# A change to a kernel

A Trainium2 kernel in raw Bass. Each change is traced through the code before it is run; then its result is given, and at the end why.

## The inputs

The reference program's inputs, by name, type and shape:

~~~text
x: float32 [4, 512, 256]
ctx_1024: float32 [4, 64, 256]
L0_xattn_Wv: float32 [256, 256]
L0_xattn_Wk: float32 [256, 256]
L0_xattn_Wq: float32 [256, 256]
L0_xattn_Wo: float32 [256, 256]
L0_xattn_bo: float32 [256]
L0_ffn_router_w: float32 [256, 8]
L0_ffn_router_b: float32 [8]
L0_ffn_w1: float32 [8, 256, 512]
L0_ffn_b1: float32 [8, 512]
L0_ffn_w2: float32 [8, 512, 256]
L0_ffn_b2: float32 [8, 256]
L0_ffn_sw1: float32 [2, 256, 512]
L0_ffn_sb1: float32 [2, 512]
L0_ffn_sw2: float32 [2, 512, 256]
L0_ffn_sb2: float32 [2, 256]
~~~

## The kernel

This version passes the check below. Parts that the changes do not touch are left out, as marked.

~~~python
import numpy as np
import concourse.bass as bass
from concourse import mybir
from contextlib import ExitStack
F32 = mybir.dt.float32
F32R = mybir.dt.float32r
BF16 = mybir.dt.bfloat16
I32 = mybir.dt.int32
U32 = mybir.dt.uint32
ALU = mybir.AluOpType
ACT = mybir.ActivationFunctionType
AX = mybir.AxisListType
P = 128
B, S, D = 4, 512, 256
TOK = B * S
NT = TOK // P
TPB = S // P
L = 64
NH, HD = 16, 16
C = D // P
NJ = NH // 2
RT = 2
HPR = 4
CT = 32
NE, NSH, HF = 8, 2, 512
HC = HF // P
EPS = 1e-5
QT_TOK = 2 * P
NPAIR = NT // 2
W1C, WPE = C * HF, C * HF + HC * D
PIECE = 512
PPE = WPE // PIECE
GRP = 512
NG = TOK // GRP
TPG = GRP // P
CHUNKS = NG * NSH * HC
CPG = NSH * HC
FIRST_CHUNK = NT
ROW = D + 4
PT_TOK = 2 * P
CAP = TOK + P
FILL_ROW = NE * CAP
XG_ROWS = FILL_ROW + 2 * P
NXB = 8
NW = 4
TILES = (2 * TOK + NE * (P - 1)) // P
SINGLES = NE + 1
PAIRS = (TILES - SINGLES) // 2
SLOTS = SINGLES + PAIRS
SPILL = SINGLES + 1
NPR = 4
PIECES = [(e, k) for e in range(NE) for k in range(PPE)]
HALF_T, HALF_G = NT // 2, NG // 2
NYB, NX, NB = 6, 3, 3
SPLIT_X = {5: 1, 10: 2, 18: 3}
HIGHS = {2: 2, 3: 2, 4: 2, 6: 2, 7: 1, 8: 2, 9: 2, 11: 2, 12: 2, 13: 2, 14: 1, 19: 2, 20: 2, 23: 2, 24: 2, 27: 2, 28: 2}
LOWS = {5: 1, 6: 2, 7: 2, 10: 1, 11: 1, 14: 2, 15: 2, 16: 1, 17: 1, 18: 1, 19: 2, 20: 2, 21: 2, 22: 2, 23: 2, 24: 1, 25: 1, 26: 2, 28: 2, 29: 2}
# ... lines 58 to 61 left out
    mask8 = lay("mask8", [P, 8])
    maskK = lay("maskK", [P, HPR])
# ... lines 64 to 72 left out
    mx, sm, inv = lay("mx", [P, 2, NH]), lay("sm", [P, 2, NH]), lay("inv", [P, 2, NH])
# ... lines 74 to 89 left out
def routing_tables(lay):
    gT = lay("gT", [P, NG, P])
    oh, ohs = lay("oh", [P, 2, NT, NE]), lay("ohs", [P, NT, NE], BF16)
    rk, pk = lay("rk", [P, NT, NE]), lay("pk", [P, 2, NT, NE])
    past, past_odd = lay("past", [1, 2, NE, SPILL + PAIRS]), lay("past_odd", [1, 2, NE, SINGLES])
    at, at_odd, move = lay("at", [1, 4, SPILL + PAIRS]), lay("at_odd", [1, 3, SINGLES]), lay("move", [1, 2, SINGLES])
    return (gT, oh, ohs, rk, pk, past, past_odd, at, at_odd, move)
def words_of(t):
    return int(np.prod(t.shape[1:])) if t.dtype != BF16 else int(np.prod(t.shape[1:])) // 2
def program(nc, ios, keep, scratch):
# ... lines 100 to 102 left out
    with ExitStack() as es:
        def sb(name, shape, dt=F32):
            return es.enter_context(nc.sbuf_tensor(name, shape, dt))
        def sem(name):
            return es.enter_context(nc.semaphore(name))
        (WkT, WvT, ctxT, Wq, WqT, xTs, sb2_bc, Kbd, Vbd, QT, Pr, PT, OT, WoT, bo_bc, rows, x2T, routing) = over
        sb("xres_rest", [P, NT * D - NXB * D])
        with ExitStack() as later:
            s_free = later.enter_context(nc.sbuf_tensor("s_free", [P, NSH, WPE], F32))
        s_hi = sb("s_hi", [P, NSH, WPE], F32R)
        with ExitStack() as brief:
            sraw = brief.enter_context(nc.sbuf_tensor("sraw", [P, NSH, WPE], F32))
        s_lo = sb("s_lo", [P, NSH, WPE], F32R)
        xt_hi = sb("xt_hi", [P, 2, C, GRP], F32R)
        xt_lo = sb("xt_lo", [P, 2, C, GRP], F32R)
# ... lines 118 to 121 left out
        sbh = sb("sbh", [P, D])
        (rb_bc, rws, mean_w, mask8, maskK, maskV, tri, ones, iota8, ebase, ids, st1, mv1, ve1, rs1, st2, mv2, ve2, nm2, rs2, nmr, mx, sm, inv, gates,
         top, topi, topf, gap, slotf, counts, filler, idle, pair_f, offs_f, odd_f, ntf, nti, cum, onef, odds, step_f, first_f, base_f,
         fill_f, fill_i, gT, oh, ohs, rk, pk, past, past_odd, at, at_odd, move) = routing
        half = sb("half", [P, 1])
        warm = sb("warm", [P, 1])
        eps, minus = sb("eps", [P, 1]), sb("minus", [P, 1])
        b1c = sb("b1c", [P, 2, HC])
        opened, passed = sb("opened", [1, 2]), sb("passed", [1, 2, 1])
        lean, slots = sb("lean", [P, NT]), sb("slots", [P, 2, NT], I32)
        psS = es.enter_context(nc.psum_tensor("psS", [P, 2, RT, 512], F32))
        psP = es.enter_context(nc.psum_tensor("psP", [P, 2, 512], F32))
        psA = es.enter_context(nc.psum_tensor("psA", [P, 512], F32))
        psD = es.enter_context(nc.psum_tensor("psD", [P, 512], F32))
        h_bank = [psS[:, 0, i] for i in range(2)]
        y_bank = [psS[:, 1, i, 0:D] for i in range(2)] + [psP[:, i, 0:D] for i in range(2)]
        xt_bank = [psA, psD]
        gate_bank = [psS[:, 1, 0], psD[:, :]]
        gate_rows = [psS[:, 1, 1], psA[:, :]]
        hT_bank = [psS[:, 1, i] for i in range(2)]
        res_bank = [psP[:, i, 0:D] for i in range(2)]
        x_hi = xt_hi[:, 0].rearrange("p c n -> p (c n)")[:, 0:NX * D].rearrange("p (x c n) -> p x c n", x=NX, c=C)
# ... lines 144 to 152 left out
        w1_lo = [xt_lo[:, 0].rearrange("p c n -> p (c n)"), h_lo[:].rearrange("p i n -> p (i n)")]
        hp_bank = [[psS[:, i, k // 2, k % 2 * PT_TOK:(k % 2 + 1) * PT_TOK] for k in range(HC)] for i in range(2)]
        gp = sraw[:, 0].rearrange("p (i c n) -> p i c n", i=2, c=HC)
        hp_hi = s_hi[:, 1].rearrange("p (i c n) -> p i c n", i=2, c=HC)
# ... lines 157 to 160 left out
        consts, masks, fillers = sem("consts"), sem("masks"), sem("fillers")
# ... lines 162 to 165 left out
        scores_done, max_done, shift_done, exp_done = sem("scores_done"), sem("max_done"), sem("shift_done"), sem("exp_done")
# ... lines 167 to 175 left out
        route, gap_done, lean_done, ohs_ready, ranks_psum, slots_ready = sem("route"), sem("gap_done"), sem("lean_done"), sem("ohs_ready"), sem("ranks_psum"), sem("slots_ready")
# ... lines 177 to 183 left out
        hid_psum, hpre_done, ht_psum, hb_done = sem("hid_psum"), sem("hpre_done"), sem("ht_psum"), sem("hb_done")
        g3_done, h3hi_done, h3lo_done, res_psum, y_done = sem("g3_done"), sem("h3hi_done"), sem("h3lo_done"), sem("res_psum"), sem("y_done")
        wb2_done = sem("wb2_done")
        hp_psum, hphi_done, gp_done, hplo_done, b1c_done = sem("hp_psum"), sem("hphi_done"), sem("gp_done"), sem("hplo_done"), sem("b1c_done")
        w1_done = sem("w1_done")
        block = es.enter_context(nc.Block(no_gpsimd_drain=True))
        stats_at = [TPB, TPB + 1, TPB + 3, TPB + 5, TPB + 7] + list(range(TPB + 8, NT + 1))
        def stats_of(s):
            return range(*stats_at[s:s + 2]) if s + 1 < len(stats_at) else ()
        def heads(t):
            return t.rearrange("p r (h k) -> p (r h) k", k=L)
        def w_cols(t, k):
            return t[:, k * PIECE:(k + 1) * PIECE]
        def rows_at(s):
            return range(s - 7, NT) if s == NT + 5 else range(max(s - 7, 0), s - 6) if s < NT + 5 else ()
        def x2T_at(s):
            return range(s - 8, NT) if s == NT + 6 else range(max(s - 8, 0), s - 7) if s < NT + 6 else ()
        def four(t):
            return t.rearrange("p (c n) -> p c n", c=HC)
        def pieces(table, n):
            first = sum(k for m, k in table.items() if m < n)
            return range(first, first + table.get(n, 0))
        def slot_of(n):
            return n if n < SINGLES else SINGLES + (n - SINGLES) // 2
        def slot_loaded(s):
            return xg_in[s % NXB], 32 * (s // NXB + 1)
        def row(t):
            return rows[t // HALF_T][:, t % HALF_T]
        def x2T_of(t, n=1):
            first = t % HALF_T * P
            return x2T[t // HALF_T][:, :, first:first + n * P]
        @block.sync
        def _(sp):
# ... lines 217 to 234 left out
            def expert(e, half):
                sp.dma_start(wraw[e][:, half * W1C:(half + 1) * W1C], w[e, :, half * W1C:(half + 1) * W1C]).then_inc(w_in[e][half], 16)
            def store(q):
                sp.wait_ge(acc_done, TPG * (q + 1))
                sp.dma_start(out[q * GRP:(q + 1) * GRP, :].rearrange("(t p) d -> p t d", p=P), xres[:, TPG * q:TPG * (q + 1)]).then_inc(acc_stored, 16)
            sp.wait_ge(qt_sb, NPAIR)
            sp.wait_ge(sbh_done, 2)
            sp.wait_ge(v_done, 4)
            sp.wait_ge(k_done, HPR)
            for e in (0, 1):
                for half in range(2):
# ... lines 246 to 293 left out
        def _(pool):
            pool.memset(mean_w[:], 1.0 / D).then_inc(masks, 1)
            pool.memset(mask8[:], float(HD) ** -0.5).then_inc(masks, 1)
            pool.memset(maskV[:], 1.0).then_inc(masks, 1)
            pool.memset(half[:], -0.5).then_inc(masks, 1)
            pool.memset(eps[:], EPS).then_inc(masks, 1)
            pool.memset(minus[:], -1.0).then_inc(masks, 1)
            pool.wait_ge(masks, 6)
            pool.affine_select(out=mask8[:], in_=mask8[:], compare_op=ALU.is_ge, fill=0.0, base=0,
                               pattern=[[-HD, 8]], channel_multiplier=1).then_inc(masks, 1)
            pool.affine_select(out=maskV[:, 0:1], in_=maskV[:, 0:1], compare_op=ALU.is_ge, fill=0.0, base=L - 1,
                               pattern=[[0, 1]], channel_multiplier=-1).then_inc(masks, 1)
            pool.affine_select(out=maskV[:, 1:2], in_=maskV[:, 1:2], compare_op=ALU.is_ge, fill=0.0, base=-L,
                               pattern=[[0, 1]], channel_multiplier=1).then_inc(masks, 1)
            pool.wait_ge(masks, 9)
            pool.affine_select(out=mask8[:], in_=mask8[:], compare_op=ALU.is_ge, fill=0.0, base=HD - 1,
                               pattern=[[HD, 8]], channel_multiplier=-1).then_inc(masks, 1)
            pool.wait_ge(masks, 10)
            pool.tensor_tensor(out=maskK[:], in0=mask8[:, 0:HPR], in1=mask8[:, HPR:2 * HPR], op=ALU.add).then_inc(masks, 1)
            pool.memset(ident[:], 0.0).then_inc(consts, 1)
            pool.wait_ge(consts, 1)
            pool.affine_select(out=ident[:], in_=ident[:], compare_op=ALU.not_equal, fill=1.0, base=0,
                               pattern=[[-1, P]], channel_multiplier=1).then_inc(consts, 1)
            def rstd1(b):
                pool.wait_ge(mv1_done, TPB * (b + 1))
                pool.tensor_tensor(out=ve1[:, b * TPB:(b + 1) * TPB], in0=mv1[:, b * TPB:(b + 1) * TPB, 1], in1=eps[:].to_broadcast([P, TPB]),
                                   op=ALU.add).then_inc(ve1_done, 1)
                pool.wait_ge(ve1_done, b + 1)
                pool.tensor_tensor(out=rs1[:, b * TPB:(b + 1) * TPB], in0=ve1[:, b * TPB:(b + 1) * TPB],
                                   in1=half[:].to_broadcast([P, TPB]), op=ALU.pow).then_inc(rs1_done, 1)
            def add_bias(t):
                pool.wait_ge(st1_done, t + 1)
                pool.tensor_tensor(out=xres[:, t], in0=xres[:, t], in1=bo_bc[:], op=ALU.add).then_inc(xbo_done, 1)
            def constants():
                pool.memset(tri[:], 0.0).then_inc(consts, 1)
# ... lines 329 to 334 left out
                pool.iota(iota8[:], pattern=[[1, NE]], base=0, channel_multiplier=0,
                          allow_small_or_imprecise_dtypes=True).then_inc(consts, 1)
                pool.iota(ebase[:], pattern=[[CAP, NE]], base=0, channel_multiplier=0,
                          allow_small_or_imprecise_dtypes=True).then_inc(consts, 1)
                exact = dict(channel_multiplier=0, allow_small_or_imprecise_dtypes=True)
                last = (TILES - 1) // 2
# ... lines 341 to 358 left out
            def fill_unused(k):
                if k == 0:
                    pool.wait_ge(consts, 24)
                if k < 2:
                    unused = xg_d[FILL_ROW + k * P:FILL_ROW + (k + 1) * P, :]
                    pool.dma_start(unused[:, 0:D], filler[:, 0:D]).then_inc(fillers, 16)
                    pool.dma_start(unused[:, D:ROW], idle[:, k]).then_inc(fillers, 16)
                else:
                    pool.dma_start(out[TOK + (k - 2) * P:TOK + (k - 1) * P, :], filler[:, 0:D]).then_inc(fillers, 16)
# ... lines 368 to 372 left out
            def shared_low(k):
                pool.wait_ge(s_hi_done, k + 1)
                s, c = k // PPE, slice(k % PPE * PIECE, (k % PPE + 1) * PIECE)
                pool.tensor_tensor(out=s_lo[:, s, c], in0=sraw[:, s, c], in1=s_hi[:, s, c].bitcast(F32), op=ALU.subtract).then_inc(s_lo_done, 1)
            def weigh(h, sign):
                pool.tensor_scalar(out=rows[h][:, :, D + 1], in0=lean[:, h * HALF_T:(h + 1) * HALF_T], scalar1=sign, scalar2=0.5,
                                   op0=ALU.mult, op1=ALU.add).then_inc(weights_done, 1)
            def scatter(k, t):
                pool.indirect_dma_start(xg_d, bass.IndirectOffsetOnAxis(ap=slots[:, k, t:t + 1], axis=0),
                                        row(t), None).then_inc(scattered[t // HALF_T][k], 16)
            for s in range(NT + 10):
                if s in (3, 5, 9):
                    rstd1((s + 3) // 4)
                if s % 2 == 0 and 5 <= s - 1 < NT + 5:
                    t = s - 6
                    pool.wait_ge(mv2_done, t + 2)
                    pool.tensor_tensor(out=ve2[:, t:t + 2], in0=mv2[:, t:t + 2, 1], in1=eps[:].to_broadcast([P, 2]), op=ALU.add).then_inc(ve2_done, 1)
                    pool.tensor_tensor(out=nm2[:, t:t + 2], in0=mv2[:, t:t + 2, 0], in1=minus[:].to_broadcast([P, 2]), op=ALU.mult).then_inc(ve2_done, 1)
                    pool.wait_ge(ve2_done, t + 2)
                    pool.tensor_tensor(out=rs2[:, t:t + 2], in0=ve2[:, t:t + 2], in1=half[:].to_broadcast([P, 2]), op=ALU.pow).then_inc(pow2_done, 1)
                    pool.wait_ge(pow2_done, t // 2 + 1)
                    pool.tensor_tensor(out=nmr[:, t:t + 2], in0=nm2[:, t:t + 2], in1=rs2[:, t:t + 2], op=ALU.mult).then_inc(rs2_done, 1)
# ... lines 395 to 397 left out
                if s == 8:
                    pool.wait_ge(ld_small, 16 * 4)
                    pool.tensor_tensor(out=sbh[:], in0=sb2_bc[:, 0], in1=sb2_bc[:, 1], op=ALU.add).then_inc(sbh_done, 1)
                    pool.wait_ge(sbh_done, 1)
                    pool.tensor_scalar(out=sbh[:], in0=sbh[:], scalar1=1.0 / NSH, scalar2=None, op0=ALU.mult).then_inc(sbh_done, 1)
# ... lines 403 to 437 left out
            for e in range(NE):
                pool.tensor_tensor(out=b2_bc[:, e], in0=b2_bc[:, e], in1=sbh[:], op=ALU.add).then_inc(b2_done, 1)
            pool.wait_ge(tabs_ready, 3)
            pool.wait_ge(acc_stored, 16 * NG)
            pool.memset(opened[:], 0.0).then_inc(in_turn, 1)
            pool.wait_ge(in_turn, 1)
            def scatter_add(n):
                pool.wait_ge(y_done, n + 1)
                pool.indirect_dma_start(out, bass.IndirectOffsetOnAxis(ap=meta[:, n, 0:1].bitcast(U32), axis=0),
                                        y[:, n % NYB], None, compute_op=ALU.add).then_inc(y_out[n % NW], 16)
            def landed(n):
                pool.wait_ge(y_out[n % NW], 16 * (n // NW + 1))
# ... lines 450 to 453 left out
            for j in range(PAIRS):
# ... lines 455 to 457 left out
                for k, turn in enumerate(turns):
                    pool.wait_ge(y_out[(n - k - 1) % NW], turn)
                pool.tensor_tensor(out=passed[:, j % 2], in0=opened[:, 0:1], in1=opened[:, 1:2], op=ALU.add).then_inc(in_turn, 1)
                pool.wait_ge(in_turn, j + 2)
                landed(n - 3)
# ... lines 463 to 468 left out
        def _(act):
            A = nc.scalar
            A.dma_start(ctxT[:], ctxT_in).then_inc(ld_ctx, 16)
            A.dma_start(xres[:, 0:TPB], x[:, 0:TPB]).then_inc(ld_x[0], 16)
            act.wait_ge(masks, 6)
            A.activation(warm[:], half[:], ACT.Exp)
            def queries(p):
                act.wait_ge(qt_psum, p + 1)
                if p >= 2:
                    act.wait_ge(scores_done, 2 * (p - 1))
                A.activation(QT[:, p % 2], psD[:, :].rearrange("p (f n) -> p f n", f=C), ACT.Copy).then_inc(qt_sb, 1)
            for u, (bank, ready, done) in enumerate(((psD, q0_psum, q0_sb), (psA, qt_psum, qt_sb))):
                act.wait_ge(ready, 1)
                A.activation(QT[:, 0, :, u * P:(u + 1) * P], bank[:, 0:D].rearrange("p (f n) -> p f n", f=C), ACT.Copy).then_inc(done, 1)
            act.wait_ge(k0_done, 1)
            act.wait_ge(masks, 11)
            kt = psP[:, 0].rearrange("p (f b k) -> p f b k", f=C, k=L)
            for h in range(HPR):
                A.activation(Kbd[:, :, 1:B, h], kt[:, :, 1:B], ACT.Copy, scale=maskK[:, h:h + 1]).then_inc(k_done, 1)
            queries(1)
            def value_copies(i, bank):
                act.wait_ge(v_psum, i + 1)
                for j in range(2):
                    v = bank.rearrange("p (b h d) -> p (b h) d", b=2, d=2 * HD)[:, :, j * HD:(j + 1) * HD]
                    o = Vbd[:, 2 * i:2 * i + 2].rearrange("p b (h d) -> p (b h) d", d=2 * HD)[:, :, j * HD:(j + 1) * HD]
                    A.activation(o, v, ACT.Copy, scale=maskV[:, j:j + 1]).then_inc(v_done, 1)
            def shared_high(k):
                s, c = k // PPE, slice(k % PPE * PIECE, (k % PPE + 1) * PIECE)
                if k % PPE == 0:
                    act.wait_ge(ld_s[s], 16)
                A.activation(s_hi[:, s, c], sraw[:, s, c], ACT.Copy).then_inc(s_hi_done, 1)
            def x_high(q):
                act.wait_ge(x2t_sb, TPG * (q + 1))
                if q >= 2:
                    act.wait_ge(h_psum, CPG * (q - 1))
                A.activation(xt_hi[:, q % 2], x2T_of(TPG * q, TPG), ACT.Copy).then_inc(xhi_done, 1)
            def high(i):
                e, k = PIECES[i]
                act.wait_ge(w_in[e][k // 2], 16)
                if e == 5 and k == 0:
                    act.wait_ge(fill_out, 16 * NE)
                    act.wait_ge(fillers, 16 * 7)
                A.activation(w_cols(w_hi[:, e], k), w_cols(wraw[e], k), ACT.Copy).then_inc(hi_done[e], 1)
            def tile_high(t):
                act.wait_ge(xt_psum, t + 1)
                if t >= NX:
                    act.wait_ge(hid_psum, t - NX + 1)
                else:
                    act.wait_ge(h_psum, CHUNKS - CPG)
                A.activation(x_hi[:, t % NX], xt_bank[t % 2][:, 0:D].rearrange("p (c n) -> p c n", c=C), ACT.Copy).then_inc(x3hi_done, 1)
            for s in range(FIRST_CHUNK + CHUNKS):
# ... lines 520 to 531 left out
                if s < NT:
                    if s % TPB == 0:
                        act.wait_ge(rs1_done, s // TPB + 1)
                    act.wait_ge(shift_done, s + 1)
                    A.activation(Pr[:, s % NPR], Pr[:, s % NPR], ACT.Exp, scale=rs1[:, s:s + 1]).then_inc(exp_done, 1)
                if s == 1:
                    value_copies(0, psA[:, :])
# ... lines 539 to 542 left out
                if 2 <= s < NT + 2:
                    t = s - 2
                    act.wait_ge(pt_psum, t + 1)
                    if t >= 2:
                        act.wait_ge(ot_psum, t - 1)
                    A.activation(PT[:, t % 2].rearrange("p (a j) n -> p a (j n)", a=2), psP[:], ACT.Copy).then_inc(pt_sb, 1)
                if 3 <= s < 3 + NSH * PPE:
                    shared_high(s - 3)
# ... lines 551 to 580 left out
            def pair_high(i):
                act.wait_ge(xt_psum, SINGLES + i + 1)
                if i >= 2:
                    act.wait_ge(hp_psum, 2 * (i - 1))
                else:
                    act.wait_ge(h_psum, CHUNKS)
                A.activation(xp_hi[:, i % 2], xt_bank[(SINGLES + i) % 2][:, :], ACT.Copy).then_inc(x3hi_done, 1)
            def pair_bias(i):
                e = act.value_load(slot_tab[0:1, SLOTS + SINGLES + i:SLOTS + SINGLES + i + 1], min_val=0, max_val=NE - 1)
                A.activation(b1c[:, i % 2], b1T[:, bass.ds(e, 1), :].squeeze(1), ACT.Copy).then_inc(b1c_done, 1)
            def weighted_bias(n, e):
                sem_in, count = slot_loaded(slot_of(n))
                act.wait_ge(sem_in, count)
                if n == 0:
                    act.wait_ge(b2_done, NE)
                if n == 1:
                    act.wait_ge(acc_stored, 16 * NG)
                if n >= NB:
                    act.wait_ge(y_done, n - NB + 1)
                A.activation(wb2[n % NB], b2_bc[:, bass.ds(e, 1), :].squeeze(1), ACT.Copy,
                             scale=meta[:, n, 1:2]).then_inc(wb2_done, 1)
# ... lines 602 to 655 left out
        def _(dve):
            V = nc.vector
            def stats(t):
                if t % TPB == 0:
                    dve.wait_ge(ld_x[t // TPB], 16)
                V.bn_stats(st1[:, t], xres[:, t]).then_inc(st1_done, 1)
            def aggregate(t):
                dve.wait_ge(st1_done, t + 1)
                V.bn_aggr(mv1[:, t], st1[:, t]).then_inc(mv1_done, 1)
            dve.wait_ge(mean_psum, 1)
            V.tensor_tensor(out=WqT[:], in0=Wq[:], in1=psA[:, 0:D].unsqueeze(1).to_broadcast([P, C, D]), op=ALU.subtract).then_inc(wq_done, 1)
            dve.wait_ge(k_psum, 1)
            dve.wait_ge(masks, 11)
            V.tensor_tensor(out=Kbd[:, :, 0], in0=psP[:, 0].rearrange("p (f b k) -> p f b k", f=C, k=L)[:, :, 0].unsqueeze(2).to_broadcast([P, C, HPR, L]),
                            in1=maskK[:].unsqueeze(1).unsqueeze(3).to_broadcast([P, C, HPR, L]), op=ALU.mult).then_inc(k0_done, 1)
            for t in range(TPB):
                stats(t)
            for t in range(TPB):
                aggregate(t)
            routed = [0]
            def chain(ins):
                routed[0] += 1
                ins.then_inc(route, 1)
                dve.wait_ge(route, routed[0])
            def x_low(q):
                dve.wait_ge(xhi_done, q + 1)
                if q >= 2:
                    dve.wait_ge(h_psum, CPG * (q - 1))
                V.tensor_tensor(out=xt_lo[:, q % 2], in0=x2T_of(TPG * q, TPG), in1=xt_hi[:, q % 2].bitcast(F32),
                                op=ALU.subtract).then_inc(xlo_done, 1)
            def output(q):
                dve.wait_ge(x1_done, TPG * (q + 1))
                dve.wait_ge(rows_done, TPG * (q + 1))
                dve.wait_ge(y_psum, CPG * (q + 1))
                for u in range(TPG):
                    V.scalar_tensor_tensor(out=xres[:, TPG * q + u], in0=y_bank[u], scalar=1.0 / NSH, in1=xres[:, TPG * q + u],
                                           op0=ALU.mult, op1=ALU.add).then_inc(acc_done, 1)
            def low(i):
                e, k = PIECES[i]
                dve.wait_ge(hi_done[e], k + 1)
                V.tensor_tensor(out=w_cols(w_lo[:, e], k), in0=w_cols(wraw[e], k), in1=w_cols(w_hi[:, e], k).bitcast(F32),
                                op=ALU.subtract).then_inc(lo_done, 1)
            def choose(h):
                dve.wait_ge(gates_psum, h + 1)
                own = slice(h * HALF_T, (h + 1) * HALF_T)
                V.tensor_tensor(out=gates[:, own], in0=gate_rows[h][:, 0:HALF_T * CT].rearrange("p (t e) -> p t e", e=CT)[:, :, 0:NE],
                                in1=rb_bc[:].unsqueeze(1).to_broadcast([P, HALF_T, NE]), op=ALU.add).then_inc(gates_read, 1)
                dve.wait_ge(gates_read, h + 1)
                for t in range(h * HALF_T, (h + 1) * HALF_T):
                    ins = V.max(out=top[:, t], in_=gates[:, t])
                chain(ins)
            def indices(h):
                own = slice(h * HALF_T, (h + 1) * HALF_T)
                for t in range(h * HALF_T, (h + 1) * HALF_T):
                    ins = V.max_index(out=topi[:, t], in_max=top[:, t], in_values=gates[:, t])
                chain(ins)
                V.tensor_tensor(out=gap[:, own], in0=top[:, own, 1], in1=top[:, own, 0], op=ALU.subtract).then_inc(gap_done, 1)
                chain(V.tensor_copy(topf[:, :, own].rearrange("p k t -> p t k"), topi[:, own, 0:2]))
            def one_hot(h):
                own = slice(h * HALF_T, (h + 1) * HALF_T)
                for k in range(2):
                    ins = V.tensor_tensor(out=oh[:, k, own], in0=iota8[:].unsqueeze(1).to_broadcast([P, HALF_T, NE]),
                                          in1=topf[:, k, own].unsqueeze(2).to_broadcast([P, HALF_T, NE]), op=ALU.is_equal)
                chain(ins)
                V.tensor_tensor(out=ohs[:, own], in0=oh[:, 0, own], in1=oh[:, 1, own], op=ALU.add).then_inc(ohs_ready, 1)
            def place(h):
                own = slice(h * HALF_T, (h + 1) * HALF_T)
                dve.wait_ge(ranks_psum, h + 1)
                if h == 1:
                    V.tensor_copy(counts[:], psD[0:1, NT * NE:(NT + 1) * NE])
                chain(V.tensor_tensor(out=rk[:, own], in0=psD[:, h * HALF_T * NE:(h + 1) * HALF_T * NE].rearrange("p (t e) -> p t e", e=NE),
                                      in1=ebase[:].unsqueeze(1).to_broadcast([P, HALF_T, NE]), op=ALU.add))
                for k in range(2):
                    ins = V.tensor_tensor(out=pk[:, k, own], in0=oh[:, k, own], in1=rk[:, own], op=ALU.mult)
                chain(ins)
                chain(V.reduce_sum(slotf[:, :, own], pk[:, :, own], axis=AX.X))
                V.tensor_copy(slots[:, :, own], slotf[:, :, own]).then_inc(slots_ready, 1)
            def tables_of_experts():
                chain(V.tensor_scalar(out=nti[:, 0], in0=counts[0:1, :], scalar1=float(P - 1), scalar2=None, op0=ALU.add))
# ... lines 735 to 748 left out
            def tables_of_pairs():
# ... lines 750 to 762 left out
                V.scalar_tensor_tensor(out=first_f[:], in0=at[:, 3, SPILL:], scalar=0.0, in1=past[:, 0, NE - 1, SPILL:],
                                       op0=ALU.is_equal, op1=ALU.max)
                chain(V.scalar_tensor_tensor(out=at[:, 2], in0=at[:, 3], scalar=float(PT_TOK), in1=at[:, 0], op0=ALU.mult, op1=ALU.add))
            def tables_of_slots():
                V.scalar_tensor_tensor(out=turn_tab[:].rearrange("p (k t) -> p k t", k=2), in0=first_f[:].unsqueeze(1).to_broadcast([1, 2, PAIRS]),
                                       scalar=16.0, in1=base_f[:, :, 1:1 + PAIRS], op0=ALU.mult, op1=ALU.add).then_inc(tabs_ready, 1)
                chain(V.scalar_tensor_tensor(out=at[:, 3], in0=past[:, 0, NE - 1], scalar=float(FILL_ROW), in1=at[:, 2], op0=ALU.mult, op1=ALU.max))
                chain(V.tensor_scalar(out=at[:, 0], in0=at[:, 3], scalar1=float(FILL_ROW), scalar2=None, op0=ALU.min))
                tab = slot_tab[:].rearrange("p (k s) -> p k s", k=2)
                V.tensor_copy(tab[:, :, SINGLES:], at[:, 0:2, SPILL:]).then_inc(tabs_ready, 1)
                chain(V.tensor_tensor(out=move[:], in0=at[:, 0:2, 1:SPILL], in1=at_odd[:, 0:2], op=ALU.subtract))
                chain(V.tensor_tensor(out=move[:], in0=move[:], in1=past_odd[:, 0, NE - 1].unsqueeze(1).to_broadcast([1, 2, SINGLES]), op=ALU.mult))
                V.tensor_tensor(out=tab[:, :, 0:SINGLES], in0=move[:], in1=at_odd[:, 0:2], op=ALU.add).then_inc(tabs_ready, 1)
            def tile_low(t):
                dve.wait_ge(x3hi_done, t + 1)
                if t >= NX:
                    dve.wait_ge(hid_psum, t - NX + 1)
                else:
                    dve.wait_ge(h_psum, CHUNKS - CPG)
                V.tensor_tensor(out=x_lo[:, t % NX], in0=xt_bank[t % 2][:, 0:D].rearrange("p (c n) -> p c n", c=C),
                                in1=x_hi[:, t % NX].bitcast(F32), op=ALU.subtract).then_inc(x3lo_done, 1)
            for s in range(FIRST_CHUNK + CHUNKS):
                if s < NT:
                    dve.wait_ge(scores_done, s + 1)
                    v = heads(psS[:, s % 2])
                    V.reduce_max(mx[:, s % 2], v, axis=AX.X).then_inc(max_done, 1)
                if 5 <= s < NT + 5:
                    t = s - 5
                    dve.wait_ge(st2_done, t + 1)
                    V.bn_aggr(mv2[:, t], st2[:, t]).then_inc(mv2_done, 1)
                if s < NT:
                    if s >= NPR:
                        dve.wait_ge(pt_psum, s - NPR + 1)
                    dve.wait_ge(max_done, s + 1)
                    V.tensor_tensor(out=Pr[:, s % NPR], in0=v, in1=mx[:, s % 2].unsqueeze(2).to_broadcast([P, NH, L]),
                                    op=ALU.subtract).then_inc(shift_done, 1)
                for t in stats_of(s):
                    stats(t)
                if 4 <= s < NT + 4:
                    t = s - 4
                    dve.wait_ge(att_psum, t + 1)
                    dve.wait_ge(xbo_done, t + 1)
                    V.tensor_tensor(out=xres[:, t], in0=psD[:, 0:D], in1=xres[:, t], op=ALU.add).then_inc(x1_done, 1)
                if 1 <= s <= NT:
                    dve.wait_ge(exp_done, s)
                    V.reduce_sum(sm[:, (s - 1) % 2], Pr[:, (s - 1) % NPR], axis=AX.X).then_inc(sum_done, 1)
                for t in stats_of(s):
                    aggregate(t)
# ... lines 811 to 851 left out
            def pair_low(i):
                dve.wait_ge(x3hi_done, SINGLES + i + 1)
                if i >= 2:
                    dve.wait_ge(hp_psum, 2 * (i - 1))
                else:
                    dve.wait_ge(h_psum, CHUNKS)
                V.tensor_tensor(out=xp_lo[:, i % 2], in0=xt_bank[(SINGLES + i) % 2][:, :], in1=xp_hi[:, i % 2].bitcast(F32),
                                op=ALU.subtract).then_inc(x3lo_done, 1)
            def pair_weights(i, k):
                e = dve.value_load(slot_tab[0:1, SLOTS + SINGLES + i:SLOTS + SINGLES + i + 1], min_val=0, max_val=NE - 1)
                if i == 0:
                    dve.wait_ge(hid_psum, SINGLES)
                elif i == 1:
                    dve.wait_ge(res_psum, SINGLES)
                else:
                    dve.wait_ge(hp_psum, 2 * (i - 1))
                a, b = ((w_hi, w1_hi), (w_lo, w1_lo))[k]
                V.tensor_copy(b[i % 2], a[:, bass.ds(e, 1), 0:W1C].squeeze(1)).then_inc(w1_done, 1)
            def weighted(n):
                sem_in, count = slot_loaded(slot_of(n))
                dve.wait_ge(sem_in, count)
                dve.wait_ge(res_psum, n + 1)
                dve.wait_ge(wb2_done, n + 1)
                if n == 0:
                    dve.wait_ge(acc_stored, 16 * NG)
                if n >= NYB:
                    dve.wait_ge(y_out[(n - NYB) % NW], 16 * ((n - NYB) // NW + 1))
                V.scalar_tensor_tensor(out=y[:, n % NYB], in0=res_bank[n % 2], scalar=meta[:, n, 1:2],
                                       in1=wb2[n % NB], op0=ALU.mult, op1=ALU.add).then_inc(y_done, 1)
            for t in range(SLOTS + 1):
                i = t - SINGLES
# ... lines 883 to 885 left out
                if 1 <= t <= SINGLES:
# ... lines 887 to 891 left out
                    V.tensor_tensor(out=hb[:, n % 2], in0=four(hT_bank[n % 2]),
                                    in1=b1T[:, bass.ds(e, 1), :].squeeze(1).unsqueeze(2).to_broadcast([P, HC, P]), op=ALU.add).then_inc(hb_done, 1)
                if t + 2 < SINGLES:
                    tile_low(t + 2)
# ... lines 896 to 930 left out
        def _(pe):
            T = nc.tensor
            pe.wait_ge(masks, 1)
            pe.wait_ge(ld_wq, 16)
            for c in range(C):
# ... lines 936 to 942 left out
            last.then_inc(k_psum, 1)
            def queries(p):
                if p == 1:
                    pe.wait_ge(ld_xT0, 16)
                elif p % 2 == 0:
                    pe.wait_ge(ld_xT[2 * p // TPB], 16)
                pe.wait_ge(qt_sb, p)
                for f in range(C):
                    for c in range(C):
                        last = T.matmul(psD[:, f * D:(f + 1) * D], WqT[:, c, f * P:(f + 1) * P], xTs[:, c, p * QT_TOK:(p + 1) * QT_TOK],
                                        start=(c == 0), stop=(c == C - 1))
                last.then_inc(qt_psum, 1)
            def scores(t):
                b = t // TPB
                if t == 0:
                    pe.wait_ge(q0_sb, 1)
                else:
                    pe.wait_ge(qt_sb, t // 2 + 1)
                if b == 0:
                    pe.wait_ge(k0_done, 1)
                else:
                    pe.wait_ge(k_done, HPR)
                if t >= 2:
                    pe.wait_ge(shift_done, t - 1)
                for c in range(C):
                    for r in range(RT):
                        own = slice(r * L, (r + 1) * L)
                        last = T.matmul(psS[:, t % 2, r, c * HPR * L:(c + 1) * HPR * L], QT[own, t // 2 % 2, c, t % 2 * P:(t % 2 + 1) * P],
                                        Kbd[own, c, b].rearrange("p h k -> p (h k)"), start=True, stop=True)
                last.then_inc(scores_done, 1)
            pe.wait_ge(wq_done, 1)
            pe.wait_ge(ld_xT[0], 16)
            for u, (bank, ready) in enumerate(((psD, q0_psum), (psA, qt_psum))):
                for f in range(C):
                    for c in range(C):
                        last = T.matmul(bank[:, f * P:(f + 1) * P], WqT[:, c, f * P:(f + 1) * P], xTs[:, c, u * P:(u + 1) * P],
                                        start=(c == 0), stop=(c == C - 1))
                last.then_inc(ready, 1)
            scores(0)
            scores(1)
            queries(1)
            scores(2)
            pe.wait_ge(ld_wv, 16)
            for i, bank in enumerate((psA[:, :], psP[:, 1])):
                for b in range(2 * i, 2 * i + 2):
                    for c in range(C):
                        for j in range(2):
                            last = T.matmul(bank[j * L:(j + 1) * L, b % 2 * D:(b % 2 + 1) * D], ctxT[:, c, b * L:(b + 1) * L], WvT[:, c],
                                            start=(c == 0), stop=(c == C - 1))
                last.then_inc(v_psum, 1)
            def gate_cols(h):
                pe.wait_ge(x2t_sb, (h + 1) * HALF_T)
                for i in range(HALF_G):
                    for c in range(C):
                        for j in range(TPG):
                            t = TPG * (HALF_G * h + i) + j
                            last = T.matmul(gate_bank[h][CT * j:CT * (j + 1), i * P:(i + 1) * P], rws[:, c], x2T_of(t)[:, c],
                                            start=(c == 0), stop=(c == C - 1))
                last.then_inc(gt_psum, 1)
            def gate_rows_out(h):
                pe.wait_ge(gt_sb, h + 1)
                for i in range(HALF_G):
                    last = T.transpose(gate_rows[h][:, i * P:(i + 1) * P], gT[:, HALF_G * h + i], ident[:])
                last.then_inc(gates_psum, 1)
            def shared_out(m):
                q, e, k = m // CPG, m % CPG // HC, m % HC
                wc = slice(W1C + k * D, W1C + (k + 1) * D)
                pe.wait_ge(hhi_done, m + 1)
                if m < CPG:
# ... lines 1012 to 1025 left out
            def x_transpose(s):
# ... lines 1027 to 1033 left out
                    pe.wait_ge(slots_ready, 2)
                else:
                    pe.wait_ge(x3lo_done, s - 1)
                for u in range(size):
                    for c in range(C):
                        first = (c * size + u) * P
                        last = T.transpose(xt_bank[s % 2][:, first:first + P], xg[:, b + u, c * P:(c + 1) * P], ident[:])
                last.then_inc(xt_psum, 1)
            for s in range(FIRST_CHUNK + CHUNKS):
                if 2 <= s < NT - 1:
                    scores(s + 1)
                for t in x2T_at(s):
                    pe.wait_ge(rows_done, t + 1)
                    pe.wait_ge(ot_sb, min(s - 3, NT))
                    first = (t - x2T_at(s)[0]) * D
                    for c in range(C):
                        last = T.transpose(psA[:, first + c * P:first + (c + 1) * P], row(t)[:, c * P:(c + 1) * P], ident[:])
                    last.then_inc(x2t_psum, 1)
                if 4 <= s < NT + 4:
                    t = s - 4
                    if t == 0:
                        pe.wait_ge(ld_wo, 16)
                    pe.wait_ge(ot_sb, t + 1)
                    pe.wait_ge(qt_sb, min(s // 2 + 2, NPAIR))
                    if t >= 1:
                        pe.wait_ge(x1_done, t)
                    for c in range(C):
                        last = T.matmul(psD[:, 0:D], OT[:, t % 2, c], WoT[:, c], start=(c == 0), stop=(c == C - 1))
                    last.then_inc(att_psum, 1)
                if 3 <= s < NT + 3:
                    t = s - 3
                    pe.wait_ge(pt_sb, t + 1)
                    if t == 0:
                        pe.wait_ge(v_done, 4)
                    if t >= 5:
                        pe.wait_ge(x2t_sb, t - 4)
                    for c in range(C):
                        for j in range(TPB):
                            own = slice(CT * j, CT * (j + 1))
                            last = T.matmul(psA[own, D + c * P:D + (c + 1) * P], Vbd[:, t // TPB, c * P + CT * j:c * P + CT * (j + 1)],
                                            PT[:, t % 2, 4 * (j // 2) + 2 * c + j % 2], start=True, stop=True)
                    last.then_inc(ot_psum, 1)
                if 2 <= s < NT + 2:
                    t = s - 2
                    pe.wait_ge(probs_done, t + 1)
                    if t == 0:
                        pe.wait_ge(consts, 2)
                        pe.wait_ge(v_done, 4)
                        pe.wait_ge(k_done, HPR)
                    else:
                        pe.wait_ge(pt_sb, t)
                    for j in range(NJ):
                        last = T.transpose(psP[:, j // 4, j % 4 * P:(j % 4 + 1) * P], Pr[:, t % NPR, 2 * j:2 * j + 2].rearrange("p h k -> p (h k)"), ident[:])
                    last.then_inc(pt_psum, 1)
                if s % 2 == 1 and 2 <= (s + 3) // 2 < NPAIR:
                    if s >= 4:
                        pe.wait_ge(x1_done, s - 3)
                    queries((s + 3) // 2)
                n = s - FIRST_CHUNK
                if n == 1:
                    gate_rows_out(0)
                if 0 <= n - 2 < CHUNKS - 2:
                    shared_out(n - 2)
                if 0 <= n < CHUNKS:
                    q, e, k = n // CPG, n % CPG // HC, n % HC
                    if n == 0:
                        pe.wait_ge(shift_done, NT - 1)
                    if n < CPG and k == 0:
                        pe.wait_ge(s_lo_done, PPE * e + 2)
                    if n % CPG == 0:
                        pe.wait_ge(xlo_done, q + 1)
                    if n >= 2:
                        pe.wait_ge(g_done, n - 1)
                    i = 0
                    for c in range(C):
                        wc = slice(c * HF + k * P, c * HF + (k + 1) * P)
                        for a, b in ((s_lo, xt_hi), (s_hi, xt_lo), (s_hi, xt_hi)):
                            last = T.matmul(h_bank[n % 2], a[:, e, wc], b[:, q % 2, c], start=(i == 0), stop=(i == 3 * C - 1))
                            i += 1
                    last.then_inc(h_psum, 1)
                if n == 0:
                    pe.wait_ge(ld_small, 16 * 4)
                    pe.wait_ge(shift_done, NT)
                    gate_cols(0)
                if n == 7:
# ... lines 1119 to 1123 left out
                if n in (3, 10):
# ... lines 1125 to 1134 left out
                    T.matmul(psD[:, h * HALF_T * NE:(h + 1) * HALF_T * NE], tri[:], ohs[:, h * HALF_T:(h + 1) * HALF_T].rearrange("p t e -> p (t e)"),
                             start=False, stop=True).then_inc(ranks_psum, 1)
                if CHUNKS - 3 <= n < CHUNKS - 1:
                    x_transpose(n - CHUNKS + 3)
# ... lines 1139 to 1237 left out
def build(nc, a, out):
    xg_d = nc.dram_tensor("xg_d", [XG_ROWS, ROW], F32, kind="Internal").ap()
    with ExitStack() as es:
        def sb(name, shape, dt=F32):
            return es.enter_context(nc.sbuf_tensor(name, shape, dt))
# ... lines 1243 to 1247 left out
        tabs_ready = es.enter_context(nc.semaphore("tabs_ready"))
        b1_in = es.enter_context(nc.semaphore("routed_b1_in"))
        acc_stored = es.enter_context(nc.semaphore("acc_stored"))
        xg_in = [es.enter_context(nc.semaphore(f"xg_in{i}")) for i in range(NXB)]
        with ExitStack() as first:
            def lay(name, shape, dt=F32):
                return first.enter_context(nc.sbuf_tensor(name, shape, dt))
            def fit(words, *tensors):
                used = sum(-(-words_of(t) // 8) * 8 for t in tensors)
                assert used <= words, (used, words)
                if used < words:
                    lay(f"rest_of_{tensors[0].name}", [P, words - used])
            xTs = lay("xTs", [P, C, TOK])
            Pr = lay("Pr", [P, NPR, NH, L])
            PT = lay("PT", [P, 2, NJ, P])
            routing_a = routing_constants(lay)
            fit(5 * WPE + WPE, xTs, Pr, PT, *routing_a)
            x2T_a, rows_a = lay("x2T_a", [P, C, TOK // 2]), lay("rows_a", [P, HALF_T, ROW])
            WkT, WvT, ctxT = lay("WkT", [P, C, D]), lay("WvT", [P, C, D]), lay("ctxT", [P, C, B * L])
            Wq, WqT = lay("Wq", [P, C, D]), lay("WqT", [P, C, D])
            fit(2 * WPE, WkT, WvT, ctxT, Wq, WqT)
            Kbd, Vbd, QT = lay("Kbd", [P, C, B, HPR, L]), lay("Vbd", [P, B, D]), lay("QT", [P, 2, C, QT_TOK])
            OT, WoT, bo_bc, sb2_bc = lay("OT", [P, 2, C, P]), lay("WoT", [P, C, D]), lay("bo_bc", [P, D]), lay("sb2_bc", [P, NSH, D])
            fit(WPE, OT, WoT, bo_bc, sb2_bc)
            routing_b = routing_tables(lay)
            fit(WPE, *routing_b)
            x2T_b, rows_b = lay("x2T_b", [P, C, TOK // 2]), lay("rows_b", [P, HALF_T, ROW])
            rows, x2T, routing = (rows_a, rows_b), (x2T_a, x2T_b), routing_a + routing_b
            over = (WkT, WvT, ctxT, Wq, WqT, xTs, sb2_bc, Kbd, Vbd, QT, Pr, PT, OT, WoT, bo_bc, rows, x2T, routing)
        w_hi = sb("w_hi", [P, NE, WPE], F32R)
        sb("end_of_rows_a", [P, HALF_T * ROW - WPE])
        with ExitStack() as second:
            wraw = [second.enter_context(nc.sbuf_tensor(f"wraw{e}", [P, WPE], F32)) for e in range(NE)]
        w_lo = sb("w_lo", [P, NE, WPE], F32R)
        sb("end_of_rows_b", [P, HALF_T * ROW - WPE])
        with ExitStack() as early:
            xres = early.enter_context(nc.sbuf_tensor("xres", [P, NT, D], F32))
# ... lines 1285 to 1287 left out
def rows_first(a):
    return a.reshape(C, P, -1).transpose(1, 0, 2)
def expert_weights(w1, w2):
    n = w1.shape[0]
    return np.concatenate([w1.reshape(n, C, P, HF).transpose(0, 2, 1, 3).reshape(n, P, C * HF),
                           w2.reshape(n, HC, P, D).transpose(0, 2, 1, 3).reshape(n, P, HC * D)], axis=2)
def kernel(**inputs):
    import concourse.bacc as bacc
# ... lines 1296 to 1298 left out
    X, F = "L0_xattn_", "L0_ffn_"
# ... lines 1300 to 1315 left out
    for name, a in laid.items():
        a = np.ascontiguousarray(a)
        arrays[f"in_{name}"] = a
        aps[name] = nc.dram_tensor(f"in_{name}", a.shape, mybir.dt.from_np(a.dtype), kind="ExternalInput").ap()
    out = nc.dram_tensor("out", (TOK + 3 * P, D), F32, kind="ExternalOutput").ap()
# ... lines 1321 to 1324 left out
~~~

## The check

Each version is built for the chip and then run in the instruction-level simulator with its race detector on. The run must end, and the outputs must be finite and agree with the reference within bounds. A version can fail by a data race, a semaphore race, a deadlock, NaN or inf, wrong values, a read of memory that it has not written, or a refusal by the build. The simulator fills memory that was never written with NaN and refuses most reads of bytes that still belong to an earlier tile. The race detector takes semaphore waits and drains, with what follows from them, as order. Queue order serves between TensorE's matmuls and transposes, except in the row-tile case below; on another engine it does not order a compute instruction's write after an earlier compute instruction's read, whatever the distance. It also counts as data races, when nothing orders them, two engines on one PSUM bank and 32-partition quadrant, reads included; two matmuls from different row tiles of one tiling mode into one bank and quadrant; and two Pool instructions in which different Q7 cores both read or both write the same 16 partitions, the cores being counted from each operand's start partition. A wait on an engine's compute instruction covers its earlier compute instructions. Most reads of SBUF or PSUM bytes last written under another tensor's name are refused, padding included.

## Change 1, to the kernel above

~~~diff
--- before.py
+++ after.py
@@ -19,8 +19,8 @@
 NH, HD = 16, 16
 C = D // P
 NJ = NH // 2
-RT = 2
-HPR = 4
+RT = 4
+HPR = 2
 CT = 32
 NE, NSH, HF = 8, 2, 512
 HC = HF // P
@@ -129,7 +129,7 @@
         b1c = sb("b1c", [P, 2, HC])
         opened, passed = sb("opened", [1, 2]), sb("passed", [1, 2, 1])
         lean, slots = sb("lean", [P, NT]), sb("slots", [P, 2, NT], I32)
-        psS = es.enter_context(nc.psum_tensor("psS", [P, 2, RT, 512], F32))
+        psS = es.enter_context(nc.psum_tensor("psS", [P, 2, 2, 512], F32))
         psP = es.enter_context(nc.psum_tensor("psP", [P, 2, 512], F32))
         psA = es.enter_context(nc.psum_tensor("psA", [P, 512], F32))
         psD = es.enter_context(nc.psum_tensor("psD", [P, 512], F32))
@@ -190,8 +190,11 @@
         stats_at = [TPB, TPB + 1, TPB + 3, TPB + 5, TPB + 7] + list(range(TPB + 8, NT + 1))
         def stats_of(s):
             return range(*stats_at[s:s + 2]) if s + 1 < len(stats_at) else ()
-        def heads(t):
-            return t.rearrange("p r (h k) -> p (r h) k", k=L)
+        def score_cols(t):
+            first = t % 2 * C * HPR * L
+            return psS[:].rearrange("p a r n -> p (a r) n")[:, :, first:first + C * HPR * L]
+        def per_bank(t):
+            return t.rearrange("p (r h) -> p r h", r=RT)
         def w_cols(t, k):
             return t[:, k * PIECE:(k + 1) * PIECE]
         def rows_at(s):
@@ -309,7 +312,9 @@
             pool.affine_select(out=mask8[:], in_=mask8[:], compare_op=ALU.is_ge, fill=0.0, base=HD - 1,
                                pattern=[[HD, 8]], channel_multiplier=-1).then_inc(masks, 1)
             pool.wait_ge(masks, 10)
-            pool.tensor_tensor(out=maskK[:], in0=mask8[:, 0:HPR], in1=mask8[:, HPR:2 * HPR], op=ALU.add).then_inc(masks, 1)
+            pool.tensor_tensor(out=mask8[:, 0:4], in0=mask8[:, 0:4], in1=mask8[:, 4:8], op=ALU.add).then_inc(masks, 1)
+            pool.wait_ge(masks, 11)
+            pool.tensor_tensor(out=maskK[:], in0=mask8[:, 0:2], in1=mask8[:, 2:4], op=ALU.add).then_inc(masks, 1)
             pool.memset(ident[:], 0.0).then_inc(consts, 1)
             pool.wait_ge(consts, 1)
             pool.affine_select(out=ident[:], in_=ident[:], compare_op=ALU.not_equal, fill=1.0, base=0,
@@ -481,7 +486,7 @@
                 act.wait_ge(ready, 1)
                 A.activation(QT[:, 0, :, u * P:(u + 1) * P], bank[:, 0:D].rearrange("p (f n) -> p f n", f=C), ACT.Copy).then_inc(done, 1)
             act.wait_ge(k0_done, 1)
-            act.wait_ge(masks, 11)
+            act.wait_ge(masks, 12)
             kt = psP[:, 0].rearrange("p (f b k) -> p f b k", f=C, k=L)
             for h in range(HPR):
                 A.activation(Kbd[:, :, 1:B, h], kt[:, :, 1:B], ACT.Copy, scale=maskK[:, h:h + 1]).then_inc(k_done, 1)
@@ -665,7 +670,7 @@
             dve.wait_ge(mean_psum, 1)
             V.tensor_tensor(out=WqT[:], in0=Wq[:], in1=psA[:, 0:D].unsqueeze(1).to_broadcast([P, C, D]), op=ALU.subtract).then_inc(wq_done, 1)
             dve.wait_ge(k_psum, 1)
-            dve.wait_ge(masks, 11)
+            dve.wait_ge(masks, 12)
             V.tensor_tensor(out=Kbd[:, :, 0], in0=psP[:, 0].rearrange("p (f b k) -> p f b k", f=C, k=L)[:, :, 0].unsqueeze(2).to_broadcast([P, C, HPR, L]),
                             in1=maskK[:].unsqueeze(1).unsqueeze(3).to_broadcast([P, C, HPR, L]), op=ALU.mult).then_inc(k0_done, 1)
             for t in range(TPB):
@@ -784,8 +789,8 @@
             for s in range(FIRST_CHUNK + CHUNKS):
                 if s < NT:
                     dve.wait_ge(scores_done, s + 1)
-                    v = heads(psS[:, s % 2])
-                    V.reduce_max(mx[:, s % 2], v, axis=AX.X).then_inc(max_done, 1)
+                    v = score_cols(s).rearrange("p r (h k) -> p r h k", k=L)
+                    V.reduce_max(per_bank(mx[:, s % 2]), v, axis=AX.X).then_inc(max_done, 1)
                 if 5 <= s < NT + 5:
                     t = s - 5
                     dve.wait_ge(st2_done, t + 1)
@@ -794,7 +799,8 @@
                     if s >= NPR:
                         dve.wait_ge(pt_psum, s - NPR + 1)
                     dve.wait_ge(max_done, s + 1)
-                    V.tensor_tensor(out=Pr[:, s % NPR], in0=v, in1=mx[:, s % 2].unsqueeze(2).to_broadcast([P, NH, L]),
+                    V.tensor_tensor(out=Pr[:, s % NPR].rearrange("p (r h) k -> p r h k", r=RT), in0=v,
+                                    in1=per_bank(mx[:, s % 2]).unsqueeze(3).to_broadcast([P, RT, NH // RT, L]),
                                     op=ALU.subtract).then_inc(shift_done, 1)
                 for t in stats_of(s):
                     stats(t)
@@ -962,12 +968,12 @@
                     pe.wait_ge(k0_done, 1)
                 else:
                     pe.wait_ge(k_done, HPR)
-                if t >= 2:
-                    pe.wait_ge(shift_done, t - 1)
+                if t >= 1:
+                    pe.wait_ge(shift_done, t)
                 for c in range(C):
                     for r in range(RT):
-                        own = slice(r * L, (r + 1) * L)
-                        last = T.matmul(psS[:, t % 2, r, c * HPR * L:(c + 1) * HPR * L], QT[own, t // 2 % 2, c, t % 2 * P:(t % 2 + 1) * P],
+                        own = slice(r * CT, (r + 1) * CT)
+                        last = T.matmul(score_cols(t)[:, r, c * HPR * L:(c + 1) * HPR * L], QT[own, t // 2 % 2, c, t % 2 * P:(t % 2 + 1) * P],
                                         Kbd[own, c, b].rearrange("p h k -> p (h k)"), start=True, stop=True)
                 last.then_inc(scores_done, 1)
             pe.wait_ge(wq_done, 1)
@@ -979,11 +985,12 @@
                                         start=(c == 0), stop=(c == C - 1))
                 last.then_inc(ready, 1)
             scores(0)
+            queries(1)
             scores(1)
-            queries(1)
-            scores(2)
             pe.wait_ge(ld_wv, 16)
             for i, bank in enumerate((psA[:, :], psP[:, 1])):
+                if i == 1:
+                    scores(2)
                 for b in range(2 * i, 2 * i + 2):
                     for c in range(C):
                         for j in range(2):
@@ -1040,8 +1047,6 @@
                         last = T.transpose(xt_bank[s % 2][:, first:first + P], xg[:, b + u, c * P:(c + 1) * P], ident[:])
                 last.then_inc(xt_psum, 1)
             for s in range(FIRST_CHUNK + CHUNKS):
-                if 2 <= s < NT - 1:
-                    scores(s + 1)
                 for t in x2T_at(s):
                     pe.wait_ge(rows_done, t + 1)
                     pe.wait_ge(ot_sb, min(s - 3, NT))
@@ -1060,6 +1065,8 @@
                     for c in range(C):
                         last = T.matmul(psD[:, 0:D], OT[:, t % 2, c], WoT[:, c], start=(c == 0), stop=(c == C - 1))
                     last.then_inc(att_psum, 1)
+                if 2 <= s < NT - 1:
+                    scores(s + 1)
                 if 3 <= s < NT + 3:
                     t = s - 3
                     pe.wait_ge(pt_sb, t + 1)
@@ -1071,7 +1078,7 @@
                         for j in range(TPB):
                             own = slice(CT * j, CT * (j + 1))
                             last = T.matmul(psA[own, D + c * P:D + (c + 1) * P], Vbd[:, t // TPB, c * P + CT * j:c * P + CT * (j + 1)],
-                                            PT[:, t % 2, 4 * (j // 2) + 2 * c + j % 2], start=True, stop=True)
+                                            PT[:, t % 2, 2 * j + c], start=True, stop=True)
                     last.then_inc(ot_psum, 1)
                 if 2 <= s < NT + 2:
                     t = s - 2
@@ -1097,7 +1104,7 @@
                 if 0 <= n < CHUNKS:
                     q, e, k = n // CPG, n % CPG // HC, n % HC
                     if n == 0:
-                        pe.wait_ge(shift_done, NT - 1)
+                        pe.wait_ge(shift_done, NT)
                     if n < CPG and k == 0:
                         pe.wait_ge(s_lo_done, PPE * e + 2)
                     if n % CPG == 0:
@@ -1267,6 +1274,7 @@
             Wq, WqT = lay("Wq", [P, C, D]), lay("WqT", [P, C, D])
             fit(2 * WPE, WkT, WvT, ctxT, Wq, WqT)
             Kbd, Vbd, QT = lay("Kbd", [P, C, B, HPR, L]), lay("Vbd", [P, B, D]), lay("QT", [P, 2, C, QT_TOK])
+            fit(2 * WPE, Kbd, Vbd, QT)
             OT, WoT, bo_bc, sb2_bc = lay("OT", [P, 2, C, P]), lay("WoT", [P, C, D]), lay("bo_bc", [P, D]), lay("sb2_bc", [P, NSH, D])
             fit(WPE, OT, WoT, bo_bc, sb2_bc)
             routing_b = routing_tables(lay)
~~~

### Trace

1. The hunks in order.
- `RT` 2→4 and `HPR` 4→2 resize `maskK` and `Kbd`, and the `k_done` count becomes 2.
- `psS` is spelled `[P, 2, 2, 512]`, still four banks.
- `heads` gives way to `score_cols` and `per_bank`.
- Pool folds `mask8` twice; `masks` now ends at 12, and ACT and DVE wait for 12.
- DVE's max and shift use views over four banks.
- `scores(t)` waits `shift_done >= t`, uses 32-row tiles and writes bank `r`.
- The preamble runs `scores(0)`, `queries(1)`, `scores(1)`, v 0, `scores(2)`, v 1. In the loop `scores(s+1)` moves behind the attention output matmul.
- The `PT` index becomes `2*j+c`.
- Chunk 0 waits `shift_done` 16.
- `fit(2 * WPE, Kbd, Vbd, QT)` is added.

2. Masks. After the third round of selects `masks` is 10. The first add writes `mask8[:, 0:4]`, giving `p//16 mod 4`, and reaches 11. `pool.wait_ge(masks, 11)` then orders the second add, which gives `p//16 mod 2` in two columns and reaches 12. Both are SBUF adds on Pool, each core on its own partitions. The first add's in-place operand has the identical range. ACT and DVE wait for 12 before they read `maskK`. `maskV` is complete at 9, so it is not touched.

3. Do the heads still match? A score column group at bank r, chunk c, head h holds true head `8c + 2r + h`, since rows 32r..32r+31 hold two heads of 16. `Pr` index is `4r + 2c + h`. Transpose j takes `Pr` heads 2j and 2j+1, so j = 2r + c. The output tile for columns `c*P + 32j` needs r = j, hence `2*j + c`. Check: c=1, j=3 gives index 7, `Pr` heads 14 and 15, true heads 14 and 15. The values agree.

4. Shapes. `C*HPR*L` = 256 columns per tile; t even takes columns 0..255 of each bank, t odd 256..511. Each matmul writes 128 columns: c=0 0..127, c=1 128..255. `Kbd[own, c, b]` is 2·64 = 128 wide. The max input is [P,4,4,64] with output [P,4,4]. The subtract has three free dimensions on the PSUM side, with steps 512, 64 and 1. The `maskK` broadcast already has three unmergeable free dimensions in an accepted instruction of the same kind. Only one tensor input is PSUM, as the Trainium skill's PSUM page requires. Output to `Pr` is SBUF.

5. Row tiles. Can two row tiles meet in one bank and quadrant? Row tile r always writes `[:, r, ...]`, meaning bank r, for both c and every t. Starts 0, 32, 64, 96 are the legal ones in the tensor engine page. Tiles with different r land in different banks.

6. PE against DVE on the four banks. `scores(1)` waits `shift_done` 1, `scores(2)` waits 2, `scores(8)` waits 8, `scores(15)` waits 15. The shift of t-1 is DVE's last read of that tile, and its wait covers the preceding max. DVE reads tile t only after `scores_done` t+1, while the next PE write waits for shift t. Shared banks with different columns are therefore ordered both ways. Chunk 0 writes bank 0, which tile 15 now also uses; `pe.wait_ge(shift_done, NT)` closes that.

7. Does the tighter wait deadlock? First trips: shift(0) needs `scores(0)`. `scores(1)` then runs, shift(1) follows in DVE trip 1, and `scores(2)` follows that. `queries(1)` sits ahead and waits only `qt_sb` 1 and its load; `scores(2)` needs `qt_sb` 2, which ACT gives after `k_done`, whose inputs are already issued. Its `psD` write comes after the ACT copies of both first halves.

8. Loop. In PE trip s, `scores(s+1)` waits shift(s). Shift(s) needs `scores(s)` from trip s-1 and `pt_psum` s-3, produced in trip s-2. The preceding DVE trip needs `att_psum` s-4, from trip s-1, and `exp_done` s-1. At s=8 this means scores 8, pt 5, att 4, exp 7, all issued earlier. The last, s=14, issues `scores(15)`; DVE trip 15 then raises `shift_done` to 16 for chunk 0.

9. The attention matmul now precedes `scores(s+1)`. At s=6 it waits `qt_sb` 5, whose copy p=4 waits `scores_done` 6; `scores(5)` came in trip 4. At s=14 it waits `qt_sb` 8, and p=7 waits `scores_done` 14, reached in trip 12. The loop calls of ACT's `queries`, and DVE lines 811 to 851, are left out; no printed line makes a cycle.

10. Waits that formerly came with early scores. The x2T transposes have their own `rows_done` and `ot_sb` waits. Their previous `psA` reader is closed by `pe.wait_ge(x2t_sb, t - 4)` before the prior OT matmul: in trip 10, t=7 waits 3, covering the copy of tile 2 before trip 11 writes tile 3. `queries` carries `x1_done` and `qt_sb`. The v matmuls on `psA` follow `scores(1)`, which waits `qt_sb` 1.

11. Space. `Kbd` is 1024 words, `Vbd` 1024, `QT` 1024: 3072 of 4096, with 1024 filler words. Earlier `Kbd` had 2048 and the three filled 4096 exactly, so everything after keeps its address. `maskK` pads to 8 words either way.

12. Do the raw expert loads still respect these bytes? Two WPE precede `Kbd`, so `wraw2` now covers `Kbd` and `Vbd`, and `wraw3` covers `QT` and filler; previously `wraw2` was `Kbd` alone and `Vbd` lay in `wraw3`. A load of expert 2 must now follow the last `Vbd` read, PE trip 18. The waits for experts 2 and 3 are in left-out lines 246 to 293. If they waited for scores only, this would race; nothing printed shows it. Experts 0 and 1 cover the unchanged 2 WPE block and keep their printed waits.

13. `k_done`: HPR = 2 increments, and all printed waits use `HPR`. No literal 4 remains for it.

14. Weighing. No printed line gives a fault. The riskiest visible access is PE writing the other half of banks DVE reads, closed by `pe.wait_ge(shift_done, t)`. The residual risk is `Vbd` moving under `wraw2`, a possible data race decided by unseen waits; second comes a cycle through unseen ACT placement. The forecast is a pass, with moderate confidence.

Verdict before the run: it passes the check (chance of passing: 66 in 100).

### Result

The version passed the check. It also gave the right result on a Trainium2 chip.

## Why change 1 passed

A near version failed with a data race:

~~~text
RaceCondition: Single-core race (core 0)
WRITE(wraw4) without proper synchronization with prior op READ(ohs) which is PE instruction #573, but this WRITE is only synchronized with PE instructions through #546. The current op is SDMA packets on HWDGE queue of SP (qSPDynamicHW) engines 0,1,2,3,4,5,6,7,8,9,10,11,12,13,14,15 (#29 on engine 0).
Prior Instruction I-5684 :  PE Matmult out=[dt.float32@psD_set:[[512, 128], [1, 64]]] in=[dt.bfloat16@ohs_set:[[128, 128], [1, 64]], dt.bfloat16@tri_set:[[128, 128], [1, 128]]] start_tensor_calc=False stop_tensor_calc=True tile_size=(128, 128) tile_position=(0, 0)  update:S[ranks_psum]++1
[cut]
~~~

From that version to this one:

~~~diff
--- before.py
+++ after.py
@@ -1275,4 +1275,5 @@
             fit(2 * WPE, WkT, WvT, ctxT, Wq, WqT)
             Kbd, Vbd, QT = lay("Kbd", [P, C, B, HPR, L]), lay("Vbd", [P, B, D]), lay("QT", [P, 2, C, QT_TOK])
+            fit(2 * WPE, Kbd, Vbd, QT)
             OT, WoT, bo_bc, sb2_bc = lay("OT", [P, 2, C, P]), lay("WoT", [P, C, D]), lay("bo_bc", [P, D]), lay("sb2_bc", [P, NSH, D])
             fit(WPE, OT, WoT, bo_bc, sb2_bc)
~~~

The riskiest place was the SBUF layout. In the code `WPE` is 2048 words. `Kbd` shrinks from 2048 to 1024 words, while `Vbd` and `QT` hold 1024 each, so the group falls from 4096 to 3072. `fit(2 * WPE, Kbd, Vbd, QT)` adds 1024 filler words, so all later tensors keep their addresses. `wraw0` starts at `WkT`; `wraw2` and `wraw3` cover this group, `wraw4` covers the `OT` group, and `wraw5` starts at `routing_tables`.

The near version lacks only that line, so everything after `QT` lies 1024 words lower. `gT` (512) and `oh` (256) precede `ohs` (64), putting `ohs` at words 1792 to 1855 of `wraw4`. The message names that pair: the DMA into `wraw4` is ordered with PE only through #546, while the ranks matmul reading `ohs` is #573. In the passing version `ohs` lies in `wraw5`. The waits before the loads of experts 2 to 5 are left out, but the run shows them sufficient for this layout.

The rule, from the message: a DMA write needs a wait covering the last read of the bytes it replaces, where that read is by another engine's compute instruction.

The other risk, PE writing one half of a bank while DVE reads the other, is closed by `pe.wait_ge(shift_done, t)`, and for chunk 0 by `pe.wait_ge(shift_done, NT)`.

The trace in hindsight. Step 11 decided it: 3072 words plus 1024 of filler. Step 12 correctly followed the move into the raw expert loads.

Two false steps. Step 9 says "p=7 waits `scores_done` 14, reached in trip 12"; ACT waits `2 * (p - 1)`, which is 12, raised by `scores(11)` in trip 10. The conclusion stands. Step 2 says "After the third round of selects"; 10 comes after the second round.

Steps 9 and 12 rested on left-out lines. The pass settles in the simulator that ACT's placement of `queries` makes no cycle and that the load of expert 2 follows the last read of `Vbd`.

To carry over. When a tensor in a hand-laid region shrinks, recount the region's words and check that each later tensor still lies under the raw buffer whose load waits for its last reader.
